# A change to a kernel

A Trainium2 kernel in raw Bass. Each change is traced through the code before it is run; then its result is given, and at the end why.

## The inputs

The reference program's inputs, by name, type and shape:

~~~text
L0_attn_inputs: float32 [4, 1024, 128]
L0_attn_nu_log: float32 [128]
L0_attn_theta_log: float32 [128]
L0_attn_B_re: float32 [128, 128]
L0_attn_B_im: float32 [128, 128]
L0_attn_C_re: float32 [128, 128]
L0_attn_C_im: float32 [128, 128]
L0_attn_D: float32 [128]
L0_attn_gamma_log: float32 [128]
L0_ffn_router_w: float32 [8, 128]
L0_ffn_router_b: float32 [8]
L0_ffn_w1: float32 [8, 1024, 128]
L0_ffn_b1: float32 [8, 1024]
L0_ffn_w2: float32 [8, 128, 512]
L0_ffn_b2: float32 [8, 128]
~~~

## The kernel

This version passes the check below. Parts that the changes do not touch are left out, as marked.

~~~python
from contextlib import ExitStack
import concourse.bass as bass
from concourse import mybir
FP32 = mybir.dt.float32
FP16 = mybir.dt.float16
I32 = mybir.dt.int32
ACT = mybir.ActivationFunctionType
ALU = mybir.AluOpType
AX = mybir.AxisListType.X
P = 128
BATCH, SEQ = 4, 1024
TOK = BATCH * SEQ
GT = SEQ // P
NE, HID, TOPK = 8, 512, 2
HB = HID // P
SLOT = 256
NTILE = TOPK * TOK // SLOT + NE - 1
# ... lines 18 to 27 left out
BUFS = 2
STEP = 4
PEEL = 6
# ... lines 31 to 36 stand in the diff
    ctx = ExitStack()
    with ctx:
        def sb(name, shape, dt=FP32):
            return ctx.enter_context(nc.sbuf_tensor(name, shape, dt))
        def sem(name):
            return ctx.enter_context(nc.semaphore(name))
        rows_dram = [nc.dram_tensor(f"rows{f}", [NE * REG + SLOT, ROWW], FP32, kind="Internal").ap() for f in range(2)]
        y_dram = [nc.dram_tensor(f"y{f}", [TOPK * TOK, P], FP32, kind="Internal").ap() for f in range(2)]
        xres = sb("xres", [P, BATCH, GT, P])
        yin = sb("yin", [P, 2, TOPK, GT, P])
        xn = sb("xn", [P, 2, GT, P])
        xnt = sb("xnt", [P, 3, SEQ])
# ... lines 49 to 55 left out
        ident = sb("ident", [P, P])
        ident16 = sb("ident16", [P, P], FP16)
        before = sb("before", [P, P], FP16)
# ... lines 59 to 63 left out
        wst = sb("wst", [P, 2, 2 * HID + HB * P])
# ... lines 65 to 71 left out
        dest_i = sb("dest_i", [P, TOPK, BATCH, GT], I32)
# ... lines 73 to 95 left out
        toff = sb("toff", [P, NTILE])
        tex = sb("tex", [P, NTILE])
        toff_i = sb("toff_i", [P, 2, NTILE], I32)
        tex_i = sb("tex_i", [P, 2, NTILE], I32)
# ... lines 100 to 102 left out
        dest = sb("dest", [P, STEP, 2], I32)
        weight = sb("weight", [P, STEP, 2])
        xt_t = sb("xt_t", [P, BUFS, 2, SLOT], FP16)
# ... lines 106 to 117 stand in the diff
        double = sb("double", [P, TURNS])
        trig = sb("trig", [P, 8, TURNS])
# ... lines 120 to 135 stand in the diff
        xt16 = xt[:, :, :, 0:P].bitcast(FP16)
        logit_ps, rank_ps = bank[2], bank[3]
        t16 = [t[:, :].bitcast(FP16) for t in t_ps]
# ... lines 139 to 141 left out
        s_pool = sem("s_pool")
# ... lines 143 to 150 left out
        s_xnt = sem("s_xnt")
        s_hi = sem("s_hi")
        s_low = sem("s_low")
# ... lines 154 to 171 left out
        s_up = [sem(f"s_up{j}") for j in range(HB)]
        s_gate = [sem(f"s_gate{j}") for j in range(HB)]
        s_act = [sem(f"s_act{j}") for j in range(HB)]
# ... lines 175 to 177 left out
        s_yout = sem("s_yout")
        s_ygo = sem("s_ygo")
        s_xgo = sem("s_xgo")
# ... lines 181 to 187 stand in the diff
        s_bud = sem("s_bud")
        s_prod = sem("s_prod")
        s_cx = sem("s_cx")
        s_x2 = sem("s_x2")
# ... lines 192 to 199 stand in the diff
            return g % 2 if kind == "lru" else 2
        def sent_before(f, tile):
            count = lambda n: (n - tile % STEP + STEP - 1) // STEP
            return f * count(NTILE) + count(tile)
# ... lines 204 to 206 left out
        def expert_tiles(eng, f, tile):
            def peeled(t):
                tile(t, t, lambda u: f * NTILE + t + u, lambda u, each: each * sent_before(f, t + u))
            for t in range(PEEL):
                peeled(t)
            with eng.Fori(H0, H1) as h:
                made = {}
                def value(step, const):
                    if (step, const) not in made:
                        made[step, const] = eng.snap(h * step + const)
                    return made[step, const]
                for t in range(PEEL, PEEL + STEP):
                    tile(t, value(STEP, t - STEP), lambda u: value(STEP, f * NTILE + t + u - STEP),
                         lambda u, each: value(each, each * (sent_before(f, t + u) - 1)))
            for t in range(REST, NTILE):
                peeled(t)
        block = ctx.enter_context(nc.Block())
        @block.sync
# ... lines 225 to 236 stand in the diff
                        sp.dma_start(dst, src).then_inc(s_small, 16)
            for e in range(NE):
                if e >= 2:
                    sp.wait_ge(s_wl, 2 * (e - 1))
                sp.dma_start(wst[:, e % 2, 0:2 * HID], w1_t[:, e, :]).then_inc(s_w[e % 2], 16)
                sp.dma_start(wst[:, e % 2, 2 * HID:], w2_t[:, e, :]).then_inc(s_w[e % 2], 16)
            for f in range(2):
                sp.wait_ge(s_tab, f + 1)
                for e in range(NE):
                    row0 = sp.value_load(pad_i[0:1, f, e:e + 1], min_val=0, max_val=NE * REG - SLOT)
                    sp.dma_start(rows_dram[f][bass.ds(row0, SLOT), :].rearrange("(p r) w -> p r w", r=2),
# ... lines 248 to 250 left out
                sp.wait_ge(s_sent, 16 * TOPK * BATCH * GT * (f + 1))
                sp.wait_ge(s_pad, 16 * (NE + 1) * (f + 1))
                def load(t, s, n, dma):
                    row0 = sp.value_load(toff_i[0:1, f, bass.ds(s, 1)], min_val=0, max_val=NE * REG)
                    wait(sp, s_t, n(1 - STEP))
                    wait(sp, s_dest, n(1 - STEP))
# ... lines 257 to 259 left out
                    expert = sp.value_load(tex_i[0:1, f, bass.ds(s, 1)], min_val=0, max_val=NE - 1)
                    wait(sp, s_act[HB - 1], n(1 - STEP))
                    sp.dma_start(bias[:, t % STEP, :].unsqueeze(1), b1g[:, bass.ds(expert, 1), :])\
                        .then_inc(s_bias[t % STEP], 16)
                sp.wait_ge(s_b1u, 1)
                expert_tiles(sp, f, load)
                for t in range(NTILE - STEP, NTILE):
                    sp.wait_ge(s_ysent[t % STEP], 32 * (sent_before(f, t) + 1))
                for g in range(BATCH):
                    n = f * BATCH + g
                    if n >= 2:
# ... lines 271 to 281 stand in the diff
            pool.memset(ident[:, :], 0.0).then_inc(s_pool, 1)
            pool.memset(before[:, :], 1.0).then_inc(s_pool, 1)
# ... lines 284 to 291 stand in the diff
            pool.affine_select(out=before[:, :], in_=before[:, :], compare_op=ALU.is_gt, fill=0.0, base=0,
                               pattern=[[1, P]], channel_multiplier=-1).then_inc(s_pool, 1)
            pool.memset(ones16[:, :], 1.0).then_inc(s_pool, 1)
            for m in range(TURNS):
                ins = pool.memset(double[:, m:m + 1], float(1 << m))
            ins.then_inc(s_pool, 1)
# ... lines 298 to 303 stand in the diff
                            in_=rows[:, k, g, t, :], in_offset=None).then_inc(s_sent, 16)
            last_row = pool.to_reg(TOPK * TOK - 1)
            def take_meta(t, n, dma):
# ... lines 307 to 311 left out
            def send_y(f, t, n):
                pool.wait_ge(s_yout, n(1))
# ... lines 314 to 320 left out
            def pair_outputs(f, g):
                n = f * BATCH + g
                pool.wait_ge(s_yin[n % 2], 16 * TOPK * (n // 2 + 1))
                pool.tensor_tensor(yin[:, n % 2, 0, :, :], yin[:, n % 2, 0, :, :], yin[:, n % 2, 1, :, :],
                                   ALU.add).then_inc(s_ypair, 1)
# ... lines 326 to 337 left out
        def _(act_e):
            def normalise(n):
                kind, f, g = order[n]
                act_e.wait_ge(s_rstd, n + 1)
                if n >= 2:
                    act_e.wait_ge(s_tr, 2 * (n - 1))
                    kind2, f2, g2 = order[n - 2]
                    if kind2 == "ffn":
                        act_e.wait_ge(s_low, f2 * BATCH + g2 + 1)
                for t in range(GT):
                    ins = nc.scalar.activation(xn[:, n % 2, t, :], xres[:, g, t, :], ACT.Identity,
                                               scale=rstd[:, n % 2, t:t + 1], bias=shift[:, n % 2, t:t + 1])
                ins.then_inc(s_xn, 1)
            def transposed(n):
                kind, f, g = order[n]
                if kind == "ffn" and f * BATCH + g > 0:
                    act_e.wait_ge(s_logit, f * BATCH + g)
                if kind == "lru" and g >= 2:
                    act_e.wait_ge(s_cx, 2 * (g - 1))
                for c in range(2):
                    act_e.wait_ge(s_tr, 2 * n + c + 1)
                    nc.scalar.copy(xnt[:, xnt_of(n), c * HALF:(c + 1) * HALF], t_ps[c][:, :]).then_inc(s_xnt, 1)
            def high_part(f, g):
                n = number["ffn", f, g]
                act_e.wait_ge(s_xn, n + 1)
# ... lines 363 to 368 stand in the diff
                nc.scalar.activation(edif[:, q % 2, :], dif[:, q % 2, :], ACT.Exp).then_inc(s_edif, 1)
            def weight_high(e):
                act_e.wait_ge(s_w[e % 2], 32 * (e // 2 + 1))
                nc.scalar.mul(w1h[:, e * 2 * HID:(e + 1) * 2 * HID], wst[:, e % 2, 0:2 * HID], WS).then_inc(s_wh, 1)
                nc.scalar.mul(w2h[:, e * HB * P:(e + 1) * HB * P], wst[:, e % 2, 2 * HID:], WS).then_inc(s_wh, 1)
            normalise(0)
            transposed(0)
            high_part(0, 0)
            for g in range(BATCH):
                if g + 1 < BATCH:
                    normalise(g + 1)
# ... lines 380 to 385 stand in the diff
            act_e.wait_ge(s_b2, 1)
# ... lines 387 to 394 stand in the diff
                                     bias=bias[:, t % STEP, j:j + 1]).then_inc(s_gate[j], 1)
            def act_high(t, half, n):
                act_e.wait_ge(s_act[2 * half + 1], n(1))
                if half == 0:
                    wait(act_e, s_down, n(1 - BUFS))
                nc.scalar.copy(acth[:, t % BUFS, 2 * half:2 * half + 2, :],
                               act[:, 2 * half:2 * half + 2, :]).then_inc(s_acth[half], 1)
            def weighted(t, n, dma):
                act_e.wait_ge(s_dest, n(1))
                wait(act_e, s_ysent[t % STEP], dma(0, 32))
                act_e.wait_ge(s_down, n(1))
# ... lines 406 to 408 left out
                ins.then_inc(s_yout, 1)
            def tile(t, s, n, dma):
                act_e.wait_ge(s_bias[t % STEP], dma(STEP, 16))
# ... lines 412 to 415 left out
                gates(t, 3, n)
                act_high(t, 1, n)
                if t >= 1:
# ... lines 419 to 438 stand in the diff
                weighted(t, lambda u: f * NTILE + t + u, lambda u, each: each * sent_before(f, t + u))
        @block.vector
        def _(dve):
            count = [0]
            def link(ins):
                count[0] += 1
                ins.then_inc(s_chain, 1)
                dve.wait_ge(s_chain, count[0])
            V = nc.vector
            def over_e(a):
                return a.unsqueeze(2).to_broadcast([P, GT, NE])
# ... lines 450 to 455 left out
            dve.wait_ge(s_pool, 9)
            V.tensor_copy(ident16[:, :], ident[:, :]).then_inc(s_const, 1)
# ... lines 458 to 463 left out
            def statistics(n):
                kind, f, g = order[n]
                for t in range(GT):
                    ins = V.bn_stats(bn[:, t, :], xres[:, g, t, :])
                link(ins)
                if n >= 2:
                    dve.wait_ge(s_xn, n - 1)
                for t in range(GT):
                    ins = V.bn_aggr(mv[:, n % 2, t, :], bn[:, t, :])
                link(ins)
                r, r_i = rstd[:, n % 2, :], rstd[:, n % 2, :].bitcast(I32)
                v, square, minus_half_v = [newton[:, i, :] for i in range(3)]
                link(V.tensor_scalar(v, mv[:, n % 2, :, 1], EPS, None, ALU.add))
                V.tensor_scalar(minus_half_v, v, -0.5, None, ALU.mult)
                link(V.tensor_scalar(guess_i[:, :], v.bitcast(I32), 1, None, ALU.logical_shift_right))
                link(V.tensor_scalar(r_i, guess_i[:, :], -1.0, float(0x5f3759df), ALU.mult, ALU.add))
                for _ in range(3):
                    link(V.tensor_tensor(square, r, r, ALU.mult))
                    link(V.tensor_tensor(square, square, minus_half_v, ALU.mult))
                    link(V.scalar_tensor_tensor(r, square, 1.5, r, ALU.add, ALU.mult))
                V.scalar_tensor_tensor(shift[:, n % 2, :], mv[:, n % 2, :, 0], -1.0, rstd[:, n % 2, :],
                                       ALU.mult, ALU.mult).then_inc(s_rstd, 1)
            def row_parts(f, g):
                n = number["ffn", f, g]
# ... lines 488 to 495 stand in the diff
                link(V.tensor_tensor(tmp8[:, :, :], tmp8[:, :, :], over_t(rev_f[:, 0:NE]), ALU.mult))
                link(V.tensor_reduce(rr[:, :], tmp8[:, :, :], AX, ALU.max))
                link(V.tensor_tensor(o[:, :, :], tmp8[:, :, :], over_e(rr[:, :]), ALU.is_equal))
            def choose(f, g):
                q = f * BATCH + g
                dve.wait_ge(s_logit, q + 1)
                link(V.tensor_tensor(lg[:, :, :], logit_ps[:, 0:GT * NE].rearrange("p (t e) -> p t e", e=NE),
                                     over_t(rbb[:, :]), ALU.add))
# ... lines 504 to 508 left out
                V.tensor_tensor(dif[:, q % 2, :], m2[:, :], m1[:, :], ALU.subtract).then_inc(s_dif, 1)
                V.tensor_tensor(oh[:, q % 2, :, :], oh1[:, :, :], oh2[:, :, :], ALU.add).then_inc(s_oh, 1)
                dve.wait_ge(s_oh, q + 1)
                link(V.tensor_reduce(seen1[:, :], oh[:, q % 2, :, :].rearrange("p t e -> p e t"), AX, ALU.add))
                V.tensor_tensor(seen[:, f, g + 1, :], seen[:, f, g, :], seen1[:, :], ALU.add).then_inc(s_lg, 1)
# ... lines 514 to 561 left out
            def weight_low(e):
                for i, (hi, lo, a, b) in enumerate(((w1h, w1l, 0, 2 * HID), (w2h, w2l, 2 * HID, 2 * HID + HB * P))):
                    w = b - a
                    dve.wait_ge(s_wh, 2 * e + i + 1)
                    V.scalar_tensor_tensor(lo[:, e * w:(e + 1) * w], wst[:, e % 2, a:b], WS, hi[:, e * w:(e + 1) * w],
                                           ALU.mult, ALU.subtract).then_inc(s_wl, 1)
# ... lines 568 to 572 left out
            def exponential(dst, src, w):
                t, k, acc = [ex[:, i, 0:w] for i in range(3)]
                k_i, two_k = [ex_i[:, i, 0:w] for i in range(2)]
                link(V.tensor_scalar(t, src, -87.0, 88.0, ALU.max, ALU.min))
                link(V.tensor_scalar(k_i, t, LOG2_E, None, ALU.mult))
                link(V.tensor_copy(k, k_i))
                link(V.scalar_tensor_tensor(t, k, -LN2_HIGH, t, ALU.mult, ALU.add))
                link(V.scalar_tensor_tensor(t, k, -LN2_LOW, t, ALU.mult, ALU.add))
                link(V.tensor_scalar(two_k, k, 127.0, float(1 << 23), ALU.add, ALU.mult))
                factorial, coefficients = 1.0, [1.0]
                for i in range(1, 10):
                    factorial *= i
# ... lines 585 to 601 stand in the diff
                link(V.tensor_copy(turns, turns_i[:, :]))
                for part in TWO_PI_PARTS:
                    link(V.scalar_tensor_tensor(angle, turns, -part, angle, ALU.mult, ALU.add))
                link(V.tensor_scalar(half, angle, 0.5, None, ALU.mult))
                link(V.tensor_tensor(square, half, half, ALU.mult))
# ... lines 607 to 611 left out
                pair = ((sine, of_sine), (cosine, of_cosine))
# ... lines 613 to 615 left out
                for i in range(1, len(of_sine) - 1):
                    for acc, c in pair:
                        ins = V.scalar_tensor_tensor(acc, acc, c[i], square, ALU.add, ALU.mult)
                    link(ins)
                for acc, c in pair:
                    ins = V.tensor_scalar(acc, acc, c[-1], None, ALU.add)
                link(ins)
                link(V.tensor_tensor(sine, sine, half, ALU.mult))
                V.scalar_tensor_tensor(s_all, sine, 2.0, cosine, ALU.mult, ALU.mult)
                link(V.scalar_tensor_tensor(c_all, sine, -2.0, sine, ALU.mult, ALU.mult))
                link(V.tensor_scalar(c_all, c_all, 1.0, None, ALU.add))
                link(V.tensor_tensor(turns, c_all, c_all, ALU.mult))
                link(V.tensor_tensor(square, s_all, s_all, ALU.mult))
# ... lines 629 to 645 stand in the diff
                dve.wait_ge(s_ypair, n + 1)
# ... lines 647 to 674 stand in the diff
                    sl = xres[:, g, 4 * c:4 * c + 4, :].rearrange("p t d -> p (t d)")
                    ins = V.tensor_tensor(sl, sl, y_ps[c][:, :], ALU.add)
                ins.then_inc(s_x2, 1)
                dve.wait_ge(s_x2, g + 1)
            def first_statistics(g):
                dve.wait_ge(s_xin[g], 32)
                statistics(g)
            first_statistics(0)
            dve.wait_ge(s_small, 16 * 12)
            V.tensor_scalar(b1g[:, :, HB:2 * HB], b1g[:, :, HB:2 * HB], WS, None, ALU.mult).then_inc(s_b1u, 1)
# ... lines 685 to 696 left out
                weight_low(e)
            dve.wait_ge(s_b2, 3)
# ... lines 699 to 705 stand in the diff
                              t16[t % BUFS][:, 0:2 * SLOT]).then_inc(s_xtt, 1)
            def activate(t, j, n):
                wait(dve, s_actl[j // 2], n(0))
                dve.wait_ge(s_gate[j], n(1))
                V.scalar_tensor_tensor(act[:, j, :], up_ps[j][:, SLOT:], bias[:, t % STEP, HB + j:HB + j + 1],
                                       gate[:, j, :], ALU.add, ALU.mult).then_inc(s_act[j], 1)
            def act_low(t, half, n):
                dve.wait_ge(s_acth[half], n(1))
                h2 = slice(2 * half, 2 * half + 2)
                V.tensor_tensor(actl[:, t % BUFS, h2, :], act[:, h2, :], acth[:, t % BUFS, h2, :],
                                ALU.subtract).then_inc(s_actl[half], 1)
            def tile(t, s, n, dma):
                if t < NTILE - 1:
# ... lines 719 to 721 left out
                act_low(t, 0, n)
                activate(t, 3, n)
# ... lines 724 to 745 stand in the diff
                expert_tiles(dve, f, tile)
            for g in range(BATCH):
                add_outputs(1, g)
        @block.tensor
        def _(pe):
            T = nc.tensor
            def transpose_rows(n):
                pe.wait_ge(s_xn, n + 1)
                for c in range(2):
                    if n >= 1:
                        pe.wait_ge(s_xnt, 2 * (n - 1) + c + 1)
                    for j in range(4):
                        ins = T.transpose(t_ps[c][:, j * P:(j + 1) * P], xn[:, n % 2, 4 * c + j, :], ident[:, :])
                    ins.then_inc(s_tr, 1)
            def logits(f, g):
                n, q = number["ffn", f, g], f * BATCH + g
                pe.wait_ge(s_xnt, 2 * n + 2)
                if q >= 1:
                    pe.wait_ge(s_oh, q)
                for t in range(GT):
                    ins = T.matmul(logit_ps[:, t * NE:(t + 1) * NE], xnt[:, 2, t * P:(t + 1) * P], rwt[:, :],
                                   start=True, stop=True)
                ins.then_inc(s_logit, 1)
            def rank(f, g):
                q = f * BATCH + g
                pe.wait_ge(s_oh, q + 1)
                if q >= 1:
                    pe.wait_ge(s_slot, q)
                ranks = rank_ps[:, 0:GT * NE].rearrange("p (t e) -> p t e", e=NE)
                T.matmul(ranks, before[:, :], oh[:, q % 2, :, :], start=True, stop=False)
                for t in range(GT - 1):
                    m = GT - 1 - t
                    T.matmul(ranks[:, t + 1:, :], ones16[:, :],
                             oh[:, q % 2, t, :].unsqueeze(1).to_broadcast([P, m, NE]), start=False, stop=False)
                T.matmul(ranks, ones16[:, :], seen[:, f, g, :].unsqueeze(1).to_broadcast([P, GT, NE]),
                         start=False, stop=True).then_inc(s_rank, 1)
                if g == BATCH - 1:
                    pe.wait_ge(s_lg, q + 1)
                    pe.wait_ge(s_slot, q + 1)
                    T.matmul(rank_ps[:, 128:128 + NE], ones16[:, :], seen[:, f, BATCH, :],
                             start=True, stop=True).then_inc(s_cnt, 1)
# ... lines 787 to 789 left out
            for g in range(BATCH):
                logits(0, g)
# ... lines 792 to 823 stand in the diff
                    for r in range(2):
                        ins = T.transpose(t16[t % BUFS][:, (2 * a + r) * P:(2 * a + r + 1) * P],
                                          xt16[:, t % STEP, r, a * P:(a + 1) * P], ident16[:, :])
                ins.then_inc(s_t, 1)
            def expert_of(f, s):
                return nc.values_load(tex_i[0:1, f, bass.ds(s, 1)], engines=[mybir.EngineType.PE], min_val=0,
                                      max_val=NE - 1,
                                      skip_runtime_bounds_check_because="VectorE made the table's experts: "
                                      "0 .. NE, and at most NE - 1")
            def up(e_reg, t, n):
                for j in range(HB):
# ... lines 835 to 859 left out
            def tile(f, t, s, n, dma, kept):
                if t < NTILE - 1:
# ... lines 862 to 868 left out
                kept[t] = True
                kept["expert"] = e_reg
# ... lines 871 to 898 stand in the diff
                def run(t, s, n, dma):
                    if t in (PEEL, REST):
# ... lines 901 to 903 left out
                down(expert_of(f, NTILE - 1), NTILE - 1, lambda u: b + NTILE - 1 + u)
# ... lines 905 to 920 left out
def kernel(**inputs):
# ... lines 922 to 927 left out
    for name, a in _laid_out(inputs):
        a = np.ascontiguousarray(a)
        arrays[f"in_{name}"] = a
        args.append(nc.dram_tensor(f"in_{name}", a.shape, mb.dt.from_np(a.dtype), kind="ExternalInput").ap())
    args.append(nc.dram_tensor("out_0", (BATCH, SEQ, P), mb.dt.float32, kind="ExternalOutput").ap())
# ... lines 933 to 935 left out
~~~

## The check

Each version is built for the chip and then run in the instruction-level simulator with its race detector on. The run must end, and the outputs must be finite and agree with the reference within bounds. A version can fail by a data race, a semaphore race, a deadlock, NaN or inf, wrong values, a read of memory that it has not written, or a refusal by the build. The simulator fills memory that was never written with NaN and refuses most reads of bytes that still belong to an earlier tile.

## Change 1, to the kernel above

~~~diff
--- before.py
+++ after.py
@@ -31,6 +31,9 @@
 H0, H1 = 1, 1 + (NTILE - PEEL) // STEP
 REST = PEEL + (H1 - H0) * STEP
 HALF = SEQ // 2
+CHUNK = 4
+NC = SEQ // CHUNK
+CQ = GT // CHUNK
 TURNS = SEQ.bit_length() - 1
 def macaron_block(nc, x, nu_log, theta_log, b_re, b_im, c_re_t, c_im_t, d_vec, gamma_log,
                   router_t, router_b, w1_t, b1_t, w2_t, b2, out):
@@ -106,12 +109,10 @@
         gate = sb("gate", [P, HB, SLOT])
         act = sb("act", [P, HB, SLOT])
         yout = sb("yout", [P, STEP, 2, P])
-        bst = sb("bst", [P, 2, P])
-        bt = sb("bt", [P, 2, P])
-        ct_re = sb("ct_re", [P, P])
-        ct_im = sb("ct_im", [P, P])
-        nct_im = sb("nct_im", [P, P])
-        nct_re = sb("nct_re", [P, P])
+        b_pow = sb("b_pow", [P, 2, CHUNK, P])
+        bt_pow = sb("bt_pow", [P, 2, CHUNK, P])
+        c_pow = sb("c_pow", [P, 2, CHUNK + 1, P])
+        k_lag = sb("k_lag", [P, CHUNK, P])
         diag_d = sb("diag_d", [P, P])
         vec = sb("vec", [P, 4])
         lam = sb("lam", [P, 4])
@@ -120,16 +121,21 @@
         turns_i = sb("turns_i", [P, TURNS], I32)
         ex = sb("ex", [P, 3, 4])
         ex_i = sb("ex_i", [P, 2, 4], I32)
-        ctab = sb("ctab", [P, SEQ])
-        stab = sb("stab", [P, SEQ])
+        radius = sb("radius", [P, 3])
+        power = sb("power", [P, 4, CHUNK])
+        ctab = sb("ctab", [P, NC])
+        stab = sb("stab", [P, NC])
+        states = sb("states", [P, 2, 2, NC + 1])
         b2b = yin[0:2, 0, :, :, :].rearrange("p k t d -> p k (t d)")
         b2h = yin[0:2, 1, :, :, :].rearrange("p k t d -> p k (t d)").bitcast(FP16)
         ge_hi, ge_lo = [b[:, :, :].rearrange("p j s -> p (j s)")[:, 0:NTILE * NE].rearrange("p (t e) -> p t e", e=NE)
                         for b in (gate, act)]
-        rot = [half[:, 2 * i:2 * i + 2, :].rearrange("p j s -> p (j s)") for half in (gate, act) for i in range(2)]
-        yre, yim = wst[:, 0, 0:SEQ], wst[:, 1, 0:SEQ]
-        prod = sb("prod", [P, 4, SEQ])
-        acth, actl = [prod[:, i, :].bitcast(FP16).rearrange("p (b j s) -> p b j s", b=BUFS, j=HB) for i in range(2)]
+        gate_flat, act_flat = [b[:, :, :].rearrange("p j s -> p (j s)") for b in (gate, act)]
+        rot = [gate_flat[:, i * NC:(i + 1) * NC] for i in range(4)]
+        yre, yim = [act_flat[:, i * NC:(i + 1) * NC] for i in range(2)]
+        scaled = [b[:, i * P:(i + 1) * P] for b in (gate_flat, act_flat) for i in range(2 * HID // P)]
+        acth = sb("acth", [P, BUFS, HB, SLOT], FP16)
+        actl = sb("actl", [P, BUFS, HB, SLOT], FP16)
         bank = [ctx.enter_context(nc.psum_tensor(f"bank{i}", [P, 512], FP32)) for i in range(8)]
         up_ps, y_ps, t_ps = bank[0:4], bank[4:6], bank[6:8]
         rows16 = rows[:, :, :, :, 0:P].bitcast(FP16)
@@ -181,7 +187,8 @@
         s_ysent = [sem(f"s_ysent{i}") for i in range(STEP)]
         s_yin = [sem(f"s_yin{i}") for i in range(2)]
         s_x1 = sem("s_x1")
-        s_bsc = sem("s_bsc")
+        s_row = sem("s_row")
+        s_bpow = sem("s_bpow")
         s_btr = sem("s_btr")
         s_bt = sem("s_bt")
         s_bu = sem("s_bu")
@@ -192,8 +199,9 @@
         s_x3 = sem("s_x3")
         s_out = sem("s_out")
         order = [("ffn", 0, g) for g in range(BATCH)]
-        order += [("lru", 0, 0), ("lru", 0, 1), ("lru", 0, 2), ("ffn", 1, 0), ("lru", 0, 3)]
-        order += [("ffn", 1, g) for g in range(1, BATCH)]
+        order += [("lru", 0, 0), ("lru", 0, 1)]
+        for g in range(BATCH):
+            order += [("ffn", 1, g)] + ([("lru", 0, g + 2)] if g + 2 < BATCH else [])
         number = {inst: n for n, inst in enumerate(order)}
         def xnt_of(n):
             kind, f, g = order[n]
@@ -225,12 +233,12 @@
         def _(sp):
             small = [(rwt[:, :], router_t), (rbb[:, :], router_b.partition_broadcast(P)),
                      (b1g[:, :, :], b1_t), (b2b[:, 0, :], b2.partition_broadcast(2)),
-                     (bst[:, 0, :], b_re), (bst[:, 1, :], b_im), (ct_re[:, :], c_re_t), (ct_im[:, :], c_im_t),
+                     (b_pow[:, 0, 0, :], b_re), (b_pow[:, 1, 0, :], b_im), (c_pow[:, 0, 0, :], c_re_t), (c_pow[:, 1, 0, :], c_im_t),
                      (vec[:, 0:1], nu_log), (vec[:, 1:2], theta_log), (vec[:, 3:4], d_vec), (vec[:, 2:3], gamma_log)]
             for g in range(BATCH):
                 for c in range(2):
                     ts = slice(c * GT // 2, (c + 1) * GT // 2)
-                    sp.dma_start(xres[:, g, ts, :], x[g].rearrange("(t p) d -> p t d", p=P)[:, ts, :])\
+                    sp.dma_start(xres[:, g, ts, :], x[g].rearrange("(p t) d -> p t d", p=P)[:, ts, :])\
                         .then_inc(s_xin[g], 16)
                 if g == 0:
                     for dst, src in small:
@@ -271,11 +279,11 @@
                         sp.wait_ge(s_x1, n - 1)
                     for k in range(TOPK):
                         sp.dma_start(yin[:, n % 2, k, :, :],
-                                     y_dram[f].rearrange("(k b t p) d -> k b p t d", k=TOPK, b=BATCH, p=P)[k, g])\
+                                     y_dram[f].rearrange("(k b p t) d -> k b p t d", k=TOPK, b=BATCH, p=P)[k, g])\
                             .then_inc(s_yin[n % 2], 16)
             for g in range(BATCH):
                 sp.wait_ge(s_x1, BATCH + g + 1)
-                sp.dma_start(out[g].rearrange("(t p) d -> p t d", p=P), xres[:, g, :, :]).then_inc(s_out, 16)
+                sp.dma_start(out[g].rearrange("(p t) d -> p t d", p=P), xres[:, g, :, :]).then_inc(s_out, 16)
             sp.wait_ge(s_out, 16 * BATCH)
         @block.gpsimd
         def _(pool):
@@ -284,8 +292,8 @@
             pool.iota(rev_i[:, 0:NE], pattern=[[-1, NE]], base=NE, channel_multiplier=0).then_inc(s_pool, 1)
             pool.iota(rev_i[:, NE:2 * NE], pattern=[[REG, NE]], base=0, channel_multiplier=0).then_inc(s_pool, 1)
             pool.iota(rev_i[:, 2 * NE:], pattern=[[1, NTILE]], base=0, channel_multiplier=0).then_inc(s_pool, 1)
-            pool.iota(dest_i[:, :, :, :], pattern=[[TOK, TOPK], [SEQ, BATCH], [P, GT]], base=0,
-                      channel_multiplier=1).then_inc(s_pool, 1)
+            pool.iota(dest_i[:, :, :, :], pattern=[[TOK, TOPK], [SEQ, BATCH], [1, GT]], base=0,
+                      channel_multiplier=GT).then_inc(s_pool, 1)
             pool.wait_ge(s_pool, 2)
             pool.affine_select(out=ident[:, :], in_=ident[:, :], compare_op=ALU.not_equal, fill=1.0, base=0,
                                pattern=[[-1, P]], channel_multiplier=1).then_inc(s_pool, 1)
@@ -298,6 +306,8 @@
             def send_rows(f, g):
                 pool.wait_ge(s_slot, f * BATCH + g + 1)
                 for k in range(TOPK):
+                    if k > 0:
+                        pool.wait_ge(s_row, f * BATCH + g + 1)
                     for t in range(GT):
                         pool.indirect_dma_start(
                             out=rows_dram[f], out_offset=bass.IndirectOffsetOnAxis(ap=slot_i[:, k, f, g, t:t + 1], axis=0),
@@ -363,6 +373,9 @@
                 if f > 0:
                     act_e.wait_ge(s_sent, 16 * TOPK * BATCH * GT)
                 nc.scalar.copy(rows16[:, 0, g, :, 0:P], xn[:, n % 2, :, :]).then_inc(s_hi, 1)
+            def second_row(f, g):
+                act_e.wait_ge(s_low, f * BATCH + g + 1)
+                nc.scalar.copy(rows16[:, 1, g, :, :], rows16[:, 0, g, :, :]).then_inc(s_row, 1)
             def exp_dif(f, g):
                 q = f * BATCH + g
                 act_e.wait_ge(s_dif, q + 1)
@@ -380,6 +393,7 @@
                     transposed(g + 1)
                     high_part(0, g + 1)
                 exp_dif(0, g)
+                second_row(0, g)
                 for e in (2 * g, 2 * g + 1):
                     weight_high(e)
             nc.scalar.mul(b2b[:, 1, :], b2b[:, 0, :], WS * WS).then_inc(s_b2, 1)
@@ -387,8 +401,6 @@
             nc.scalar.copy(b2h[:, 0, 0:NE * P], b2b[:, 1, :]).then_inc(s_b2, 1)
             act_e.wait_ge(s_b2, 2)
             nc.scalar.mul(b2h[:, 1, 0:NE * P], b2h[:, 0, 0:NE * P], ident[0:2, 0:1]).then_inc(s_b2, 1)
-            act_e.wait_ge(s_btr, 1)
-            nc.scalar.copy(bt[:, :, :], t_ps[0][:, 0:2 * P].rearrange("p (a d) -> p a d", a=2)).then_inc(s_bt, 1)
             def gates(t, j, n):
                 act_e.wait_ge(s_up[j], n(1))
                 nc.scalar.activation(gate[:, j, :], up_ps[j][:, 0:SLOT], ACT.Silu, scale=1.0 / WS,
@@ -419,20 +431,23 @@
                     weighted(t - 1, lambda u: n(u - 1), lambda u, each: dma(u - 1, each))
             for f in range(2):
                 if f > 0:
-                    for n in (number["lru", 0, 0], number["lru", 0, 1]):
-                        normalise(n)
-                        transposed(n)
+                    for i in range(2):
+                        act_e.wait_ge(s_btr, i + 1)
+                        nc.scalar.copy(bt_pow[:, i, :, :].rearrange("p k d -> p (k d)"), y_ps[i][:, :]).then_inc(s_bt, 1)
+                    act_e.wait_ge(s_btr, 3)
+                    nc.scalar.copy(k_lag[:, :, :].rearrange("p k d -> p (k d)"), up_ps[3][:, :]).then_inc(s_bt, 1)
+                    for g in range(2):
+                        normalise(number["lru", 0, g])
+                        transposed(number["lru", 0, g])
                     for g in range(BATCH):
-                        if g == 0:
-                            normalise(number["lru", 0, 2])
-                            transposed(number["lru", 0, 2])
-                        if g == 1:
-                            normalise(number["lru", 0, 3])
-                            transposed(number["lru", 0, 3])
                         normalise(number["ffn", 1, g])
                         transposed(number["ffn", 1, g])
                         high_part(1, g)
+                        if g + 2 < BATCH:
+                            normalise(number["lru", 0, g + 2])
+                            transposed(number["lru", 0, g + 2])
                         exp_dif(1, g)
+                        second_row(1, g)
                 act_e.wait_ge(s_tab, f + 1)
                 expert_tiles(act_e, f, tile)
                 t = NTILE - 1
@@ -488,8 +503,6 @@
                 dve.wait_ge(s_hi, f * BATCH + g + 1)
                 V.tensor_tensor(rows16[:, 0, g, :, P:2 * P], xn[:, n % 2, :, :], rows16[:, 0, g, :, 0:P],
                                 ALU.subtract).then_inc(s_low, 1)
-                dve.wait_ge(s_low, f * BATCH + g + 1)
-                link(V.tensor_copy(rows16[:, 1, g, :, :], rows16[:, 0, g, :, :]))
             def pick(o, m):
                 link(V.tensor_reduce(m[:, :], lg[:, :, :], AX, ALU.max))
                 link(V.tensor_tensor(tmp8[:, :, :], lg[:, :, :], over_e(m[:, :]), ALU.is_ge))
@@ -585,17 +598,19 @@
                     coefficients.insert(0, 1.0 / factorial)
                 horner(acc, t, coefficients)
                 link(V.tensor_tensor(dst, acc, two_k.bitcast(FP32), ALU.mult))
-            def lru_constants():
+            angle, turns, half, square, sine, cosine, c_all, s_all = [trig[:, i, :] for i in range(8)]
+            def magnitudes():
                 exponential(lam[:, 0:3], vec[:, 0:3], 3)
                 link(V.tensor_scalar(lam[:, 0:1], lam[:, 0:1], -1.0, None, ALU.mult))
-                exponential(lam[:, 3:4], lam[:, 0:1], 1)
+                exponential(radius[:, 0:1], lam[:, 0:1], 1)
+                link(V.tensor_tensor(radius[:, 1:2], radius[:, 0:1], radius[:, 0:1], ALU.mult))
+                link(V.tensor_tensor(radius[:, 2:3], radius[:, 1:2], radius[:, 1:2], ALU.mult))
+                V.tensor_scalar(diag_d[:, :], ident[:, :], vec[:, 3:4], None, ALU.mult)
                 for i in range(2):
-                    ins = V.tensor_scalar(bst[:, i, :], bst[:, i, :], lam[:, 2:3], None, ALU.mult)
-                ins.then_inc(s_bsc, 1)
-                V.tensor_scalar(diag_d[:, :], ident[:, :], vec[:, 3:4], None, ALU.mult)
-                V.tensor_scalar(nct_re[:, :], ct_re[:, :], -1.0, None, ALU.mult)
-                V.tensor_scalar(nct_im[:, :], ct_im[:, :], -1.0, None, ALU.mult)
-                angle, turns, half, square, sine, cosine, c_all, s_all = [trig[:, i, :] for i in range(8)]
+                    V.tensor_scalar(b_pow[:, i, 0, :], b_pow[:, i, 0, :], lam[:, 2:3], None, ALU.mult)
+                V.memset(states[:, :, :, 0:1], 0.0)
+                link(V.tensor_scalar(c_pow[:, 1, 0, :], c_pow[:, 1, 0, :], -1.0, None, ALU.mult))
+            def turns_of_angle():
                 dve.wait_ge(s_pool, 10)
                 link(V.tensor_scalar(angle, double[:, :], lam[:, 1:2], None, ALU.mult))
                 link(V.tensor_scalar(turns_i[:, :], angle, 1.0 / TWO_PI, None, ALU.mult))
@@ -629,17 +644,41 @@
                 link(V.tensor_tensor(square, square, turns, ALU.add))
                 link(V.tensor_scalar(square, square, -0.5, 1.5, ALU.mult, ALU.add))
                 V.tensor_tensor(c_all, c_all, square, ALU.mult)
-                V.tensor_tensor(s_all, s_all, square, ALU.mult)
+                link(V.tensor_tensor(s_all, s_all, square, ALU.mult))
+            def power_matrices():
+                p_re, p_im, p_a, p_b = [power[:, i, :] for i in range(4)]
+                V.tensor_tensor(p_re[:, 0:3], radius[:, :], c_all[:, 0:3], ALU.mult)
+                link(V.tensor_tensor(p_im[:, 0:3], radius[:, :], s_all[:, 0:3], ALU.mult))
+                V.tensor_tensor(p_a[:, 0:1], p_im[:, 0:1], p_im[:, 1:2], ALU.mult)
+                link(V.tensor_tensor(p_b[:, 0:1], p_re[:, 0:1], p_im[:, 1:2], ALU.mult))
+                V.scalar_tensor_tensor(p_re[:, 3:4], p_re[:, 0:1], p_re[:, 1:2], p_a[:, 0:1], ALU.mult, ALU.subtract)
+                link(V.scalar_tensor_tensor(p_im[:, 3:4], p_im[:, 0:1], p_re[:, 1:2], p_b[:, 0:1], ALU.mult, ALU.add))
+                column = {1: 0, 2: 1, 3: 3, 4: 2}
+                made = [(b_pow, k, ALU.subtract, ALU.add) for k in range(1, CHUNK)]
+                made += [(c_pow, k, ALU.add, ALU.subtract) for k in range(1, CHUNK + 1)]
+                for n, (m, k, _, _) in enumerate(made):
+                    im = p_im[:, column[k]:column[k] + 1]
+                    V.tensor_scalar(scaled[2 * n], m[:, 1, 0, :], im, None, ALU.mult)
+                    ins = V.tensor_scalar(scaled[2 * n + 1], m[:, 0, 0, :], im, None, ALU.mult)
+                link(ins)
+                for n, (m, k, op_re, op_im) in enumerate(made):
+                    re = p_re[:, column[k]:column[k] + 1]
+                    V.scalar_tensor_tensor(m[:, 0, k, :], m[:, 0, 0, :], re, scaled[2 * n], ALU.mult, op_re)
+                    ins = V.scalar_tensor_tensor(m[:, 1, k, :], m[:, 1, 0, :], re, scaled[2 * n + 1], ALU.mult, op_im)
+                link(ins)
+                ins = V.tensor_copy(p_a[:, 0:1], p_re[:, 0:1])
+                ins.then_inc(s_bpow, 1)
+            def turn_tables():
                 V.memset(ctab[:, 0:1], 1.0)
                 link(V.memset(stab[:, 0:1], 0.0))
-                for m in range(TURNS):
-                    n = 1 << m
-                    c_n, s_n = c_all[:, m:m + 1], s_all[:, m:m + 1]
-                    V.tensor_scalar(prod[:, 0, 0:n], stab[:, 0:n], s_n, None, ALU.mult)
-                    link(V.tensor_scalar(prod[:, 1, 0:n], ctab[:, 0:n], s_n, None, ALU.mult))
-                    V.scalar_tensor_tensor(ctab[:, n:2 * n], ctab[:, 0:n], c_n, prod[:, 0, 0:n],
+                for m in range(NC.bit_length() - 1):
+                    n, a = 1 << m, m + CHUNK.bit_length() - 1
+                    c_n, s_n = c_all[:, a:a + 1], s_all[:, a:a + 1]
+                    V.tensor_scalar(rot[0][:, 0:n], stab[:, 0:n], s_n, None, ALU.mult)
+                    link(V.tensor_scalar(rot[1][:, 0:n], ctab[:, 0:n], s_n, None, ALU.mult))
+                    V.scalar_tensor_tensor(ctab[:, n:2 * n], ctab[:, 0:n], c_n, rot[0][:, 0:n],
                                            ALU.mult, ALU.subtract)
-                    link(V.scalar_tensor_tensor(stab[:, n:2 * n], stab[:, 0:n], c_n, prod[:, 1, 0:n],
+                    link(V.scalar_tensor_tensor(stab[:, n:2 * n], stab[:, 0:n], c_n, rot[1][:, 0:n],
                                                 ALU.mult, ALU.add))
             def add_outputs(f, g):
                 n = f * BATCH + g
@@ -647,28 +686,27 @@
                 V.tensor_tensor(xres[:, g, :, :], xres[:, g, :, :], yin[:, n % 2, 0, :, :], ALU.add).then_inc(s_x1, 1)
                 dve.wait_ge(s_x1, n + 1)
             def recurrence(g):
-                for c in range(2):
-                    cols = slice(c * HALF, (c + 1) * HALF)
-                    dve.wait_ge(s_bu, 2 * g + c + 1)
-                    re, im = up_ps[0][:, :], up_ps[1][:, :]
-                    V.tensor_tensor(rot[0][:, :], ctab[:, cols], re, ALU.mult)
-                    V.tensor_tensor(rot[1][:, :], stab[:, cols], im, ALU.mult)
-                    V.tensor_tensor(rot[2][:, :], ctab[:, cols], im, ALU.mult)
-                    ins = V.tensor_tensor(rot[3][:, :], stab[:, cols], re, ALU.mult)
-                    ins.then_inc(s_bud, 1)
-                    dve.wait_ge(s_bud, 2 * g + c + 1)
-                    V.tensor_tensor(rot[0][:, :], rot[0][:, :], rot[1][:, :], ALU.add)
-                    link(V.tensor_tensor(rot[2][:, :], rot[2][:, :], rot[3][:, :], ALU.subtract))
-                    decay = lam[:, 3:4].to_broadcast([P, HALF])
-                    for y, v in ((yre, rot[0]), (yim, rot[2])):
-                        start = 0.0 if c == 0 else y[:, HALF - 1:HALF]
-                        ins = V.tensor_tensor_scan(y[:, cols], decay, v[:, :], start, ALU.mult, ALU.add)
-                    link(ins)
-                    if g > 0:
-                        dve.wait_ge(s_cx, 2 * (g - 1) + c + 1)
-                    for i, (y, tab) in enumerate(((yre, ctab), (yim, stab), (yre, stab), (yim, ctab))):
-                        ins = V.tensor_tensor(prod[:, i, cols], y[:, cols], tab[:, cols], ALU.mult)
-                    ins.then_inc(s_prod, 1)
+                dve.wait_ge(s_bu, g + 1)
+                w_re, w_im = [ps[:, 0:NC].rearrange("n (q p) -> n p q", q=CQ) for ps in up_ps[0:2]]
+                by_chunk = lambda a: a.rearrange("n (p q) -> n p q", q=CQ)
+                V.tensor_tensor(by_chunk(rot[0]), by_chunk(ctab[:, :]), w_re, ALU.mult)
+                V.tensor_tensor(by_chunk(rot[1]), by_chunk(stab[:, :]), w_im, ALU.mult)
+                V.tensor_tensor(by_chunk(rot[2]), by_chunk(ctab[:, :]), w_im, ALU.mult)
+                V.tensor_tensor(by_chunk(rot[3]), by_chunk(stab[:, :]), w_re, ALU.mult).then_inc(s_bud, 1)
+                dve.wait_ge(s_bud, g + 1)
+                V.tensor_tensor(rot[0], rot[0], rot[1], ALU.add)
+                link(V.tensor_tensor(rot[2], rot[2], rot[3], ALU.subtract))
+                decay = radius[:, 2:3].to_broadcast([P, NC])
+                V.tensor_tensor_scan(yre, decay, rot[0], 0.0, ALU.mult, ALU.add)
+                link(V.tensor_tensor_scan(yim, decay, rot[2], 0.0, ALU.mult, ALU.add))
+                for r, y, tab in zip(rot, (yre, yim, yre, yim), (ctab, stab, stab, ctab)):
+                    ins = V.tensor_tensor(r, y, tab[:, :], ALU.mult)
+                link(ins)
+                if g >= 2:
+                    dve.wait_ge(s_cx, 2 * (g - 1))
+                V.tensor_tensor(states[:, g % 2, 0, 1:], rot[0], rot[1], ALU.subtract)
+                V.tensor_tensor(states[:, g % 2, 1, 1:], rot[2], rot[3], ALU.add).then_inc(s_prod, 1)
+                dve.wait_ge(s_prod, g + 1)
             def add_recurrence(g):
                 for c in range(2):
                     dve.wait_ge(s_cx, 2 * g + c + 1)
@@ -699,7 +737,7 @@
             link(V.tensor_tensor(b2b[:, 0, :], b2b[:, 1, :], b2h[:, 0, 0:NE * P], ALU.subtract))
             V.scalar_tensor_tensor(b2p[:, :], b2b[:, 0, :], ident[0:2, 1:2], b2h[:, 1, 0:NE * P],
                                    ALU.mult, ALU.add).then_inc(s_b2, 1)
-            lru_constants()
+            magnitudes()
             def take_tile(t, n):
                 dve.wait_ge(s_t, n(1))
                 V.tensor_copy(xt_t[:, t % BUFS, :, :].rearrange("p a s -> p (a s)"),
@@ -724,22 +762,26 @@
                 act_low(t, 1, n)
             for f in range(2):
                 if f > 0:
+                    turns_of_angle()
+                    power_matrices()
                     for g in range(2):
                         add_outputs(0, g)
                         statistics(number["lru", 0, g])
+                    turn_tables()
                     recurrence(0)
-                    add_outputs(0, 2)
-                    statistics(number["lru", 0, 2])
+                    add_recurrence(0)
+                    statistics(number["ffn", 1, 0])
                     for g in range(BATCH):
-                        add_recurrence(g)
-                        statistics(number["ffn", 1, g])
+                        if g + 2 < BATCH:
+                            add_outputs(0, g + 2)
+                            statistics(number["lru", 0, g + 2])
                         if g + 1 < BATCH:
                             recurrence(g + 1)
                         row_parts(1, g)
                         choose(1, g)
-                        if g == 0:
-                            add_outputs(0, 3)
-                            statistics(number["lru", 0, 3])
+                        if g + 1 < BATCH:
+                            add_recurrence(g + 1)
+                            statistics(number["ffn", 1, g + 1])
                         weights_and_slots(1, g)
                     tile_table(1)
                 take_tile(0, lambda u: f * NTILE + u)
@@ -792,32 +834,45 @@
                 if g + 1 < BATCH:
                     transpose_rows(g + 1)
                 rank(0, g)
-            pe.wait_ge(s_bsc, 1)
-            pe.wait_ge(s_xnt, 2 * BATCH)
-            for i in range(2):
-                ins = T.transpose(t_ps[0][:, i * P:(i + 1) * P], bst[:, i, :], ident[:, :])
-            ins.then_inc(s_btr, 1)
-            def bu(g, c):
+            def lru_matrices():
+                pe.wait_ge(s_bpow, 1)
+                for i in range(2):
+                    for k in range(CHUNK):
+                        ins = T.transpose(y_ps[i][:, k * P:(k + 1) * P], b_pow[:, i, k, :], ident[:, :])
+                    ins.then_inc(s_btr, 1)
+                for k in range(CHUNK):
+                    o = up_ps[3][:, k * P:(k + 1) * P]
+                    if k == 0:
+                        T.matmul(o, ident[:, :], diag_d[:, :], start=True, stop=False)
+                    T.matmul(o, b_pow[:, 0, 0, :], c_pow[:, 0, k, :], start=(k > 0), stop=False)
+                    ins = T.matmul(o, b_pow[:, 1, 0, :], c_pow[:, 1, k, :], start=False, stop=True)
+                ins.then_inc(s_btr, 1)
+            def bu(g):
                 n = number["lru", 0, g]
-                pe.wait_ge(s_xnt, 2 * n + c + 1)
-                if 2 * g + c > 0:
-                    pe.wait_ge(s_bud, 2 * g + c)
+                pe.wait_ge(s_xnt, 2 * n + 2)
+                if g > 0:
+                    pe.wait_ge(s_bud, g)
+                tokens = xnt[:, xnt_of(n), :].rearrange("d (q j p) -> d j q p", q=CQ, j=CHUNK)
                 for i in range(2):
-                    ins = T.matmul(up_ps[i][:, :], bt[:, i, :], xnt[:, xnt_of(n), c * HALF:(c + 1) * HALF],
-                                   start=True, stop=True)
+                    for j in range(CHUNK):
+                        ins = T.matmul(up_ps[i][:, 0:NC], bt_pow[:, i, CHUNK - 1 - j, :], tokens[:, j, :, :],
+                                       start=(j == 0), stop=(j == CHUNK - 1))
                 ins.then_inc(s_bu, 1)
-            def cx(g, c):
-                pe.wait_ge(s_prod, 2 * g + c + 1)
+            def cx(g):
+                pe.wait_ge(s_prod, g + 1)
                 if g > 0:
                     pe.wait_ge(s_x2, g)
-                for t in range(c * GT // 2, (c + 1) * GT // 2):
-                    cols = slice(t * P, (t + 1) * P)
-                    o = y_ps[c][:, (t % 4) * P:(t % 4 + 1) * P]
-                    terms = [(prod[:, 0, cols], ct_re), (prod[:, 1, cols], nct_re), (prod[:, 2, cols], nct_im),
-                             (prod[:, 3, cols], nct_im), (xnt[:, g % 2, cols], diag_d)]
-                    for i, (a, m) in enumerate(terms):
-                        ins = T.matmul(o, a, m[:, :], start=(i == 0), stop=(i == len(terms) - 1))
-                ins.then_inc(s_cx, 1)
+                for q in range(CQ):
+                    for j in range(CHUNK):
+                        o = y_ps[q][:, j * P:(j + 1) * P]
+                        terms = [(states[:, g % 2, i, q:q + CQ * (P - 1) + 1:CQ], c_pow[:, i, j + 1, :])
+                                 for i in range(2)]
+                        for i in range(j + 1):
+                            t = q * CHUNK + i
+                            terms.append((xnt[:, g % 2, t * P:(t + 1) * P], k_lag[:, j - i, :]))
+                        for i, (a, m) in enumerate(terms):
+                            ins = T.matmul(o, a, m, start=(i == 0), stop=(i == len(terms) - 1))
+                    ins.then_inc(s_cx, 1)
             def transpose_tile(t, n, landed):
                 pe.wait_ge(s_xt[t % STEP], landed)
                 for a in range(2):
@@ -871,28 +926,26 @@
             for f in range(2):
                 b = f * NTILE
                 if f > 0:
+                    lru_matrices()
                     transpose_rows(number["lru", 0, 0])
-                    bu(0, 0)
+                    pe.wait_ge(s_bt, 2)
+                    bu(0)
                     transpose_rows(number["lru", 0, 1])
-                    bu(0, 1)
+                    pe.wait_ge(s_bt, 3)
+                    cx(0)
                     for g in range(BATCH):
-                        cx(g, 0)
                         if g + 1 < BATCH:
-                            bu(g + 1, 0)
-                        cx(g, 1)
-                        if g > 0:
-                            rank(1, g - 1)
-                        if g < 2:
+                            bu(g + 1)
+                        transpose_rows(number["ffn", 1, g])
+                        logits(1, g)
+                        if g + 2 < BATCH:
                             transpose_rows(number["lru", 0, g + 2])
-                        transpose_rows(number["ffn", 1, g])
                         if g + 1 < BATCH:
-                            bu(g + 1, 1)
-                        logits(1, g)
-                    rank(1, BATCH - 1)
+                            cx(g + 1)
+                        rank(1, g)
                 else:
                     pe.wait_ge(s_wl, 2 * NE)
                     pe.wait_ge(s_b2, 4)
-                    pe.wait_ge(s_bt, 1)
                 pe.wait_ge(s_tab, f + 1)
                 transpose_tile(0, lambda u: b + u, 16 * (sent_before(f, 0) + 1))
                 kept = {}
~~~

### Trace

1. The diff, hunk by hunk.
 - Constants: CHUNK=4, NC=256, CQ=GT/CHUNK=2; GT=8, TURNS=10.
 - Buffers: `bst, bt, ct_*, nct_*, prod` go; `b_pow, bt_pow, c_pow, k_lag, radius, power, states` come; `ctab/stab` shrink to 256; `rot`, `yre/yim`, `scaled` are now views of `gate`/`act`; `acth/actl` become own tensors.
 - Semaphores: `s_bsc` goes, `s_row` and `s_bpow` come.
 - Instance order, token layout "(p t)", dest iota.
 - Pool waits `s_row` for k=1; ACT does the second row copy.
 - ACT copies `bt_pow`, `k_lag`; DVE computes powers, tables, recurrence; PE `lru_matrices`, `bu`, `cx`.

2. Space. Removed per partition: bst 1024, bt 1024, four 512 = 2048, ctab/stab 8192, prod 16384: 28672 bytes. Added: b_pow 4096, bt_pow 4096, c_pow 5120, k_lag 2048, radius 12, power 64, ctab/stab 2048, states 2*2*257*4=4112, acth and actl 4096 each: 29788. Growth is about 1.1 KiB. The total is not formable from printed lines. Net semaphore count rises by one.

3. Views. gate_flat is HB*SLOT=1024 floats; rot takes 4*256=1024, yre/yim take 512 of act. `scaled` has 2*(1024//128)=16 entries. `made` has 3+4=7 entries, indices up to 13. These fit.

4. Order and xnt. Order: ffn0 0..3 (n 0-3), lru0 (4), lru1 (5), ffn1,0 (6), lru2 (7), ffn1,1 (8), lru3 (9), ffn1,2 (10), ffn1,3 (11). ACT: normalise/transposed 4, 5, then g=0: 6, then 7; g=1: 8, 9; 10; 11. PE transposes: 4, bu(0), 5, cx(0), g=0: bu(1), 6, logits, 7, cx(1), rank; g=1: bu(2), 8, logits, 9, cx(2). DVE statistics: 4, 5, 6, then 7, 8, 9, 10, 11. All three agree.

5. DVE/PE/ACT progress in f=1. Question: can the three wait in a cycle? DVE recurrence(0) waits s_bu 1, which needs s_xnt 10 (lru0 transposed) and s_bt 2. ACT's s_bt copies wait s_btr 1, 2, 3, from PE after s_bpow, produced by power_matrices before add_outputs. DVE add_recurrence(0) waits s_cx 1,2; cx(0) needs s_prod 1, s_bt 3 and PE's transpose of n=5, which needs s_xn 6: statistics(5) is before recurrence(0). For n=5, ACT normalise waits s_tr 2*(4)=8, met. In g=0 DVE: add_outputs(0,2), statistics(7): `dve.wait_ge(s_xn, 6)`, met. recurrence(1) waits s_bu 2: bu(1) needs s_xnt 12 and s_bud 1. choose(1,0) waits s_logit 5, logits needs s_xnt 14 (n=6): ACT transposed(6) waits s_logit 4. row_parts waits s_hi. PE then transposes 7: needs s_xn 8; ACT normalise(7) waits s_tr 2*6=12, from transpose of n=5. Its index n-2=5 is lru, no s_low wait. cx(1) waits s_prod 2 and s_x2 1; x2 from add_recurrence(0). rank(1,0) waits s_oh 5, s_slot 4. DVE add_recurrence(1) waits cx(1), done before rank. ACT exp_dif waits s_dif, second_row waits s_low 5; both before DVE needs edif. DVE statistics(8) waits s_xn 7. The next transposed(7) on ACT for g=2 waits `s_cx, 2*(g-1)`=2: from cx(0). transposed(9), g=3, waits s_cx 4: cx(1) precedes transpose 9. normalise(8): n-2=6 is ffn, waits s_low 5; row_parts(1,0) waits s_hi 5, issued before. No cycle appears; ACT second_row(1,0) precedes normalise(8), also fine.

6. xn reuse by lru. xn[:, n%2] for n=8 overwrites n=6, read by row_parts(1,0): guarded by s_low. n=4 over 2: ffn, s_low 3. n=5 over 3: s_low 4. n=7 over 5, n=6 over 4: s_tr. Closed.

7. xnt slots. lru uses g%2, ffn 2. cx(g) reads xnt[g%2] until s_cx 2g+2; the rewrite by g+2 waits s_cx 2(g+1). bu(g) precedes on PE in the queue. Closed. In f=0, lru slots are unused.

8. PSUM. `lru_matrices` writes y_ps[0], y_ps[1] (banks 4,5) and up_ps[3] (bank 3 = rank_ps). Previously t_ps was used. Question: is PE ordered after the last reads of banks 3, 4, 5 in f=0? PE waits `s_bpow 1`. DVE issues that after all its f=0 tile work, including act from up_ps[3], and in order. ACT reads up_ps[j] for gate; DVE activate waits s_gate, so bank 3 gate reads precede s_bpow. y_ps is read by ACT `weighted` for the last tile (`weighted(t, ...)` after expert_tiles). DVE does not visibly wait on s_yout before power_matrices. The y_ps transpose into banks 4/5 needs only s_bpow. Does anything order it after ACT's weighted of tiles NTILE-2 and NTILE-1? NTILE=8192/256+7=39. DVE between: turns_of_angle and power_matrices, with no cross wait. PE before lru_matrices ran `down(NTILE-1)`, which presumably waits s_yout for the preceding y_ps use, but the last tile's yout cannot be waited before its own down.ACT's own `act_e.wait_ge(s_btr, i + 1)` sits after its reads and orders nothing for PE.

9. Could s_bpow carry that ordering indirectly? The DVE chain before it ends with `tile(38)`: `act_low(t, 1, n)`, which waits s_acth[1]. That increment comes from ACT's act_high, issued before `weighted(38)`. Then `turns_of_angle` waits s_pool 10 and its own s_chain; `power_matrices` waits s_chain. `down(38)` consumes actl, so s_down's last increment, and ACT's `act_e.wait_ge(s_down, n(1))` with the read behind it, come after DVE's last cross-engine wait. Hence s_bpow holds no knowledge of the last s_yout. PE itself runs `down(expert_of(f, NTILE - 1), ...)` and then `lru_matrices()` with the one wait `s_bpow`. Lines 905 to 920 follow the last PE statement of the loop and could hold no printed s_yout wait between these.

10. Does `weighted` read banks 4/5? Lines 406 to 408 are left out, but it waits s_down and increments s_yout; up_ps takes banks 0 to 3 and t_ps takes 6 and 7, where tile transposes land, so the down projection has only y_ps. Before the change, the first y_ps write of f=1 was cx(0,0), behind s_prod, which sits behind add_outputs, s_ypair, s_yin, s_ysent and so s_yout of every tile. The old lru transposes used t_ps[0] in f=0. The new transposes into `y_ps[i]` move ahead of that chain. The Trainium skill states that ACT reading and TensorE writing one bank × quadrant at once is a PSUM_COLLISION, and also that engines are independent unless a semaphore stands between them. The finding stays open: PE write of banks 4/5 against ACT's read for tile 38, unordered.

11. Bank 3 for `up_ps[3]`: gate reads precede s_gate[3], which DVE waits for before s_bpow, and DVE's own reads precede it. Closed. k_lag's ACT copy precedes rank(1,0) by `pe.wait_ge(s_bt, 3)`. Closed. cx(0) over bt_pow's source: same wait. Closed.

12. gate/act aliases: power_matrices writes `act` while ACT's act_high(38,1) reads it; act_low waited s_acth[1], and act_low(0) s_acth[0]. ACT gate writes of f=1 wait s_up and s_tab 2, after DVE's recurrences. Closed.

13. rows and second_row: DVE's s_low gates the ACT copy; Pool's k=1 sends wait s_row and s_slot. Later ACT overwrites of rows in f=1 wait s_sent. Row 1 in f=1 follows high_part's s_sent wait on the same queue. Closed.

14. Math: j-th token of chunk c=2p+q is 8p+4q+j; t=4q+j matches the xnt column t*128+p and cx's t. B uses power 3-j, C uses j+1, K uses j-i; the state index q+2p holds the state before the chunk. The scan's decay r^4 is radius[2], and turn m+2 gives 4θ·2^m. p³ comes from columns 0 and 1. c_pow[1] is negated before use, and the op signs match. Values look right. states[g%2] reuse waits s_cx 2(g-1), the end of cx(g-2). Closed.

15. Weighing: no deadlock, value or unwritten-read fault stands. The y_ps overwrite has no ordering semaphore on any schedule, though DVE's long trigonometric chain would usually let ACT finish in time; a detector that goes by happens-before reports it regardless. Forecast: a data race on banks 4/5 between PE's transposes in `lru_matrices` and ACT's `weighted` of the last f=0 tile.

Verdict before the run: it fails with a data race (chance of passing: 17 in 100).

### Result

The version failed with a data race.

~~~text
PsumBankConflict: PSUM bank conflict (core 0): PE WRITE(bank4) and the earlier Activation READ(bank4) both use PSUM bank 4, partitions 0-31, and nothing orders them: the earlier instruction is Activation instruction #383 and engine PE is only synchronized with Activation instructions through #379.
Prior Instruction I-2213 : ACT Activation out=[dt.float32@yout_set+640:[[1024, 128], [1, 128]]] in=[dt.float32@bank4_set+128:[[512, 128], [1, 128]], 0, dt.float32@weight_set+5:[[8, 128], [1, 1]], 0] func=ActivationFunctionType.Identity  update:S[s_yout]++1
Current Instruction I-6554 :  PE Matmult wait:S[s_bpow]>=1 out=[dt.float32@bank4_set:[[512, 128], [1, 128]]] in=[dt.float32@ident_set:[[128, 128], [1, 128]], dt.float32@b_pow_set:[[1024, 128], [1, 128]]] start_tensor_calc=True stop_tensor_calc=True is_transpose=True tile_size=(128, 128) tile_position=(0, 0) 
~~~

## Trying a fix

Steps 8 to 10 found it: I-2213 is ACT's `weighted` read of bank 4 = `y_ps[0]`, I-6554 the first transpose of `lru_matrices`; PE's knowledge stops at ACT #379, short of #383. Waiting there for `s_yout` at NTILE = 39 covers banks 4 and 5.

~~~diff
--- before.py
+++ after.py
@@ -837,4 +837,5 @@
             def lru_matrices():
                 pe.wait_ge(s_bpow, 1)
+                pe.wait_ge(s_yout, NTILE)
                 for i in range(2):
                     for k in range(CHUNK):
~~~

`s_yout` rises once per tile, as `send_y` counts it with `n(1)`, so 39 marks the last f=0 read of both banks. No f=1 increment can come before this wait, and ACT's last `weighted` needs nothing from `lru_matrices`, so no cycle is added. No space or semaphore is added. Bank 3 is already ordered through `s_gate`. The main risk is a later fault that the first one hid, in the rest of f=1 or in left-out lines. Chance of passing: 84 in 100.

The patched version passed the check.

The patched version passed, which confirms that the missing wait was the only fault the check met; it was not run on a chip. The patch cures the fault. It gives up any overlap of the `lru_matrices` work with ACT's last `weighted` reads of f=0: the bank 3 products, which did not need the wait, stand behind it too.

## Why change 1 failed

The PSUM page of the Trainium skill gives the rule: two engines on one bank and quadrant at once raise `PSUM_COLLISION`, and the hardware does not arbitrate. Before change 1 the first `y_ps` write of f=1 stood in `cx`, behind `s_prod`, which followed `add_outputs` and so the sends of every tile's `yout`. If the two overlap on a chip, that error is raised and the read may return wrong data; this was not run.

The trace in hindsight. The trace's forecast was right. Steps 8 to 10 decided it: `s_bpow` carries no knowledge of the last `s_yout`, and PE's transposes precede any chain through `s_prod`.

Step 10 is too wide in "PE write of banks 4/5 against ACT's read for tile 38": the message shows tile 38's read in `bank4`; bank 5 would likely hold tile 37, whose `weighted` also follows `act_high(38, 1)` on ACT. Step 15 repeats it.

Steps 8 and 9 rested on left-out lines: "presumably waits s_yout", and that the lines after `down` hold no wait. The message settles the second with "nothing orders them"; it does not show what `down` waits for. Step 8's "with no cross wait" is false, and step 9's "DVE's last cross-engine wait" is loose: `turns_of_angle` has `dve.wait_ge(s_pool, 10)`, which step 9 itself names; Pool raises that semaphore in its set-up, so it says nothing of ACT's reads and the conclusion stands. Step 15's "would usually let ACT finish in time" is a guess, not run. The patched version's pass supports the closings in steps 5 and 11 to 14.

To carry over. When a change gives an engine a new or earlier access to a PSUM bank, check that a wait orders it after each other engine's last access to that bank and quadrant; a semaphore raised by a third engine's compute instruction proves only that engine's own earlier compute and what its waits carry, step by step back.
